# A change to a kernel

A Trainium2 kernel in Tile for eight cores. Each change is traced through the code before it is run; then its result is given, and at the end why.

## The reference

~~~python
import numpy as np
import jax
import jax.numpy as jnp
def _softmax(x, axis=-1):
    return jax.nn.softmax(x, axis=axis)
def _gelu(x):
    return jax.nn.gelu(x, approximate=True)
def _silu(x):
    return jax.nn.silu(x)
def _sigmoid(x):
    return jax.nn.sigmoid(x)
def _layernorm(x, axis=-1, eps=1e-05):
    m = jnp.mean(x, axis=axis, keepdims=True)
    v = jnp.var(x, axis=axis, keepdims=True)
    return (x - m) / jnp.sqrt(v + eps)
def _scatter_add(tgt, idx, src, axis=0):
    return tgt.at[idx].add(src)
def _segment_sum(src, seg, n):
    return jax.ops.segment_sum(src, seg, n)
kernel_name = 'mk_adj_preln_d1_adj_r2_9de3f3'
def setup_float32(seed: int=0):
    np.random.seed(seed)
    _w = jnp.asarray
    def _rec_inputs():
        import jax
        import jax.numpy as jnp
        _gk = jax.random.key(0)
        x = -0.003407 + 1.001 * jax.random.normal(jax.random.fold_in(_gk, 1), (3327, 128), jnp.float32)
        _w = (1.0 + jnp.arange(3327, dtype=jnp.float32)) ** (-0.5)
        _w = _w / _w.mean()
        _pij = jnp.clip(0.00120228 * _w[:, None] * _w[None, :], 0.0, 1.0)
        _a = jax.random.uniform(jax.random.fold_in(_gk, 2), (3327, 3327)) < _pij
        _a = jnp.logical_or(_a, jnp.swapaxes(_a, -1, -2))
        _a = jnp.logical_or(_a, jnp.eye(3327, dtype=bool))
        _af = _a.astype(jnp.float32)
        _af = _af * jax.random.uniform(jax.random.fold_in(_gk, 3), (3327, 3327), jnp.float32, 0.05, 1)
        adj = _af
        return (x, adj)
    x, adj = _rec_inputs()
    def _L0_gnn_setup():
        import jax, jax.numpy as jnp
        import numpy as np
        N = 512
        IN_DIM = 128
        OUT_DIM = 128
        HEADS = 4
        def _gatv2_head(x, A_shape, w1, w2, a, Wlin):
            x1 = x @ w1
            x2 = x @ w2
            E = jax.nn.leaky_relu(x1[:, None, :] + x2[None, :, :], negative_slope=0.01)
            s = E @ a
            s = jnp.tanh(s / 8.0) * 8.0
            s = jnp.exp(s) * A_shape
            s = s / jnp.sum(s, axis=-1, keepdims=True)
            out = s @ x @ Wlin.T
            return jax.nn.leaky_relu(out, negative_slope=0.01)
        key = jax.random.key(0)
        ks = jax.random.split(key, 7)
        x = jax.random.normal(ks[0], (N, IN_DIM), dtype=jnp.float32)
        A_shape = jax.random.uniform(ks[1], (N, N), dtype=jnp.float32)
        w1 = jax.random.normal(ks[2], (HEADS, IN_DIM, OUT_DIM), dtype=jnp.float32)
        w2 = jax.random.normal(ks[3], (HEADS, IN_DIM, OUT_DIM), dtype=jnp.float32)
        a = jax.random.normal(ks[4], (HEADS, OUT_DIM), dtype=jnp.float32)
        Wlin = jax.random.normal(ks[5], (HEADS, OUT_DIM, IN_DIM), dtype=jnp.float32) * (1.0 / np.sqrt(IN_DIM))
        w = jax.random.normal(ks[6], (OUT_DIM * HEADS, OUT_DIM), dtype=jnp.float32)
        return {'x': x, 'A_shape': A_shape, 'w1': w1, 'w2': w2, 'a': a, 'Wlin': Wlin, 'w': w}
    _L0_gnn_all = _L0_gnn_setup()
    _L0_gnn_in = {k: v for k, v in _L0_gnn_all.items() if k in ('w1', 'w2', 'a', 'Wlin', 'w')}
    del _L0_gnn_all
    return {'x': x, 'adj': adj, 'L0_gnn_w1': _L0_gnn_in['w1'], 'L0_gnn_w2': _L0_gnn_in['w2'], 'L0_gnn_a': _L0_gnn_in['a'], 'L0_gnn_Wlin': _L0_gnn_in['Wlin'], 'L0_gnn_w': _L0_gnn_in['w']}
def reference_float32(x, adj, L0_gnn_w1, L0_gnn_w2, L0_gnn_a, L0_gnn_Wlin, L0_gnn_w):
    import jax
    import jax.numpy as jnp
    def _L0_gnn_ref(x, A_shape, w1, w2, a, Wlin, w):
        import jax, jax.numpy as jnp
        import numpy as np
        N = 512
        IN_DIM = 128
        OUT_DIM = 128
        HEADS = 4
        def _gatv2_head(x, A_shape, w1, w2, a, Wlin):
            x1 = x @ w1
            x2 = x @ w2
            E = jax.nn.leaky_relu(x1[:, None, :] + x2[None, :, :], negative_slope=0.01)
            s = E @ a
            s = jnp.tanh(s / 8.0) * 8.0
            s = jnp.exp(s) * A_shape
            s = s / jnp.sum(s, axis=-1, keepdims=True)
            out = s @ x @ Wlin.T
            return jax.nn.leaky_relu(out, negative_slope=0.01)
        heads = [_gatv2_head(x, A_shape, w1[h], w2[h], a[h], Wlin[h]) for h in range(w1.shape[0])]
        return jnp.concatenate(heads, axis=-1) @ w
    h = jnp.maximum(_layernorm(x, axis=-1), 0.0)
    x = x + _L0_gnn_ref(h, adj, L0_gnn_w1, L0_gnn_w2, L0_gnn_a, L0_gnn_Wlin, L0_gnn_w)
    return x
_drawn_inputs = setup_float32
def setup_float32(seed=0):
    import zlib
    import numpy as np
    out = dict(_drawn_inputs(seed))
    spreads = {}
    factors = {}
    for name, (base, spread) in spreads.items():
        noise = np.random.default_rng([zlib.crc32(name.encode()), seed]).standard_normal(out[name].shape)
        drawn = base * np.exp(spread * noise) if base else spread * noise
        out[name] = jnp.asarray(drawn.astype(out[name].dtype))
    for name, factor in factors.items():
        out[name] = (out[name] * factor).astype(out[name].dtype)
    return out
def setup_inputs():
    return {k: jnp.asarray(v).astype(jnp.bfloat16) for k, v in setup_float32(0).items()}
def reference(**inputs):
    out = reference_float32(**{k: v.astype(jnp.float32) for k, v in inputs.items()})
    return jax.tree.map(lambda v: v.astype(jnp.bfloat16), out)
~~~

## The kernel

This version passes the check below. Parts that the changes do not touch are left out, as marked.

~~~python
import concourse.bass as bass
from concourse import mybir
from contextlib import ExitStack
BF = mybir.dt.bfloat16
F16 = mybir.dt.float16
F32 = mybir.dt.float32
I32 = mybir.dt.int32
AF = mybir.ActivationFunctionType
ALU = mybir.AluOpType
AX = mybir.AxisListType
N = 3327
D = 128
H = 4
NG = 108
NX = 31
NA = 104
NU = 8
# ... lines 18 to 24 stand in the diff
NUN = len(UNITS)
def input_shard_spec():
    return {}
def kernel(tc, ins, outs):
    nc = tc.nc
    adj, x = ins["adj"], ins["x"]
    out = outs[0]
    def flat(t, off, ap):
        return bass.AP(t[:, :].tensor, off, ap)
    pid = nc.sync.partition_id()
    with ExitStack() as es:
        P = es.enter_context(tc.sbuf_pool(name="main", bufs=1))
        XH = P.tile([128, NU, D], BF, name="XH")
        AP_ = tc.sbuf_pool(name="adj", bufs=1)
        AP = AP_.__enter__()
        AT = AP.tile([128, 4, NG * NX + 1], BF, name="AT")
        nc.vector.memset(AT[:, :, N:], 0.0)
# ... lines 42 to 44 left out
        nc.scalar.dma_start(out=XH[0:107, 0:4], in_=flat(x, pida * (4 * D), [[NX * D, 107], [1, 4 * D]]))
        e0 = nc.scalar.snap(pida * (4 * D) - (pida // 3) * (NX * D))
        nc.scalar.dma_start(out=XH[107:108, 0:2], in_=flat(x, e0 + 107 * NX * D, [[NX * D, 1], [1, 2 * D]]))
# ... lines 48 to 52 left out
        for c in range(4):
            c0, c1 = ccuts[c], ccuts[c + 1]
# ... lines 55 to 75 left out
        es.enter_context(tc.manual_schedule(engines={eng.PE, eng.Activation, eng.DVE}))
        IDF = P.tile([128, 128], F32, name="IDF")
        ID = P.tile([128, 128], BF, name="ID")
# ... lines 79 to 82 left out
        MK = P.tile([128, 4, 4, 2], F16, name="MK")
        nc.vector.tensor_copy(MK[:], ID16[:].rearrange("p (q x) -> p q x", q=4)[:, :, 0:4].unsqueeze(3).to_broadcast([128, 4, 4, 2]))
        ONE = P.tile([128, 128], F16, name="ONE")
# ... lines 86 to 88 left out
        PI = P.tile([128, 4], F32, name="PI")
        nc.gpsimd.iota(PI[:], pattern=[[128, 4]], base=0, channel_multiplier=1, allow_small_or_imprecise_dtypes=True)
        PX = P.tile([128, 1], I32, name="PX")
        nc.gpsimd.iota(PX[:], pattern=[[0, 1]], base=0, channel_multiplier=1)
        K = P.tile([128, NG, NA], I32, name="K")
        nr = len(RANGES) - 1
        for r in range(nr - 2):
            g0, g1 = RANGES[r], RANGES[r + 1]
            nc.gpsimd.iota(K[:, g0:g1, :], pattern=[[128, g1 - g0], [1, NA]], base=g0 * 128, channel_multiplier=0)
        PX31 = P.tile([128, 1], I32, name="PX31")
        nc.vector.tensor_scalar(out=PX31[:], in0=PX[:], scalar1=31, scalar2=None, op0=ALU.bitwise_and)
        XI = P.tile([128, 1], I32, name="XI")
        XT = P.tile([128, 1], I32, name="XT")
        nc.vector.tensor_scalar(out=XI[:], in0=PX31[:], scalar1=9, scalar2=None, op0=ALU.is_ge)
        for lo in (13, 22):
            nc.vector.tensor_scalar(out=XT[:], in0=PX31[:], scalar1=lo, scalar2=None, op0=ALU.is_ge)
            nc.vector.tensor_tensor(out=XI[:], in0=XI[:], in1=XT[:], op=ALU.add)
        nc.vector.tensor_scalar(out=XI[:], in0=XI[:], scalar1=14, scalar2=None, op0=ALU.logical_shift_left)
        PT5 = P.tile([128, 1], F32, name="PT5")
        nc.vector.tensor_scalar(out=PT5[:], in0=PX31[:], scalar1=5, scalar2=None, op0=ALU.is_ge)
        PT9 = P.tile([128, 1], F32, name="PT9")
        nc.vector.tensor_scalar(out=PT9[:], in0=PX31[:], scalar1=NT - 1, scalar2=None, op0=ALU.is_le)
        PT = P.tile([128, 2], F32, name="PT")
# ... lines 112 to 117 stand in the diff
        FV = P.tile([128, 4], F32, name="FV")
        HT = P.tile([128, OWN + 4, D], F16, name="HT")
        HL = P.tile([128, 4, D], F16, name="HL")
        nc.vector.memset(HL[96:128], 0.0)
        BN = P.tile([128, NU, 6], F32, name="BN")
        MU = P.tile([128, NU], F32, name="MU")
        RS = P.tile([128, NU], F32, name="RS")
        NB = P.tile([128, NU], F32, name="NB")
        T2 = P.tile([128, NU], F32, name="T2")
        VV = P.tile([128, NU], F32, name="VV")
        TI = P.tile([128, NU], I32, name="TI")
        nc.vector.memset(BN[96:128, 4:8], 1.0)
        def stats():
            g_ = slice(0, NG)
            for u in range(NU):
                n = NG if u < 4 else NA
                nc.vector.bn_stats(BN[0:n, u, :], XH[0:n, u, :])
            b = BN[0:NG]
            steps = [
                lambda: nc.vector.tensor_tensor(out=MU[g_], in0=b[:, :, 1], in1=b[:, :, 4], op=ALU.add),
                lambda: nc.vector.tensor_tensor(out=T2[g_], in0=b[:, :, 1], in1=b[:, :, 4], op=ALU.subtract),
                lambda: nc.vector.tensor_tensor(out=VV[g_], in0=b[:, :, 2], in1=b[:, :, 5], op=ALU.add),
                lambda: nc.vector.scalar_tensor_tensor(out=T2[g_], in0=T2[g_], scalar=0.25, in1=T2[g_], op0=ALU.mult, op1=ALU.mult),
                lambda: nc.vector.tensor_scalar(out=VV[g_], in0=VV[g_], scalar1=1.0 / D, scalar2=1e-5, op0=ALU.mult, op1=ALU.add),
                lambda: nc.vector.tensor_tensor(out=VV[g_], in0=VV[g_], in1=T2[g_], op=ALU.add),
                lambda: nc.vector.tensor_scalar(out=TI[g_], in0=VV[g_].bitcast(I32), scalar1=1, scalar2=None, op0=ALU.logical_shift_right),
                lambda: nc.vector.tensor_scalar(out=RS[g_].bitcast(I32), in0=TI[g_], scalar1=-1.0, scalar2=float(0x5F3759DF), op0=ALU.mult, op1=ALU.add)]
            for _ in range(3):
                steps += [
                    lambda: nc.vector.tensor_tensor(out=T2[g_], in0=VV[g_], in1=RS[g_], op=ALU.mult),
                    lambda: nc.vector.scalar_tensor_tensor(out=T2[g_], in0=T2[g_], scalar=-0.5, in1=RS[g_], op0=ALU.mult, op1=ALU.mult),
                    lambda: nc.vector.scalar_tensor_tensor(out=RS[g_], in0=T2[g_], scalar=1.5, in1=RS[g_], op0=ALU.add, op1=ALU.mult)]
            steps.append(lambda: nc.vector.scalar_tensor_tensor(out=NB[g_], in0=MU[g_], scalar=-0.5, in1=RS[g_], op0=ALU.mult, op1=ALU.mult))
# ... lines 151 to 153 left out
        def send_classes():
            for u in range(4):
                nc.scalar.activation(HL[0:NG, u], XH[0:NG, u], AF.Relu, bias=NB[0:NG, u:u + 1], scale=RS[0:NG, u:u + 1])
            with tc.collective(replica_groups=[list(range(8))], shared_outs=[HT[:, 0:OWN]], sems=1) as cc:
                cc.remote_dma_broadcast_einops(HT[:, 0:OWN].rearrange("p (r k) d -> p r (k d)", r=8), HL[:].rearrange("p k d -> p (k d)"), remote_sem=cc.sems[0], repeat="R p f -> S p R f")
                cc.wait_inc(cc.sems[0], 16, acquire=[HT[:, 0:OWN]])
            for r in range(nr - 2, nr):
                g0, g1 = RANGES[r], RANGES[r + 1]
# ... lines 162 to 192 stand in the diff
                nc.tensor.transpose(pt[:, h * D:(h + 1) * D], WL[:, h], ID[:])
            nc.scalar.activation(AV[:], pt[:, 512:516], AF.Copy)
            nc.scalar.activation(A99[:], pt[:, 512:516], AF.Copy, scale=0.99)
            nc.scalar.activation(WLT[:].rearrange("p h d -> p (h d)"), pt[:, 0:512], AF.Copy)
            pb = PS.tile([128, H, D], F32, name="pb")
            for h in range(H):
                nc.tensor.matmul(pb[:, h], lhsT=WL[:, h], rhs=WO[:, h], start=(h == 0), stop=(h == 3))
            nc.scalar.activation(BW[:], pb[:], AF.Copy, scale=0.01)
            p2 = PS.tile([128, 2, H, D], BF, name="p2")
            for k, w in enumerate((W2, W1)):
                for h in range(H):
                    nc.tensor.transpose(p2[:, k, h], w[:, h], ID[:])
            nc.scalar.activation(WT[:], p2[:], AF.Copy)
            p3 = PS.tile([128, 2, H], F32, name="p3")
            for k in range(2):
# ... lines 208 to 278 stand in the diff
            cols, n = grp[k], len(grp[k])
            k0 = cols[0]
            pj = PS.tile([128, 4, 128], F32, name="pj", tag="pj")
# ... lines 282 to 296 stand in the diff
            IT[k] = EP.tile([128, 4, 128], F16, name="IT", tag="IT", bufs=3)
            nc.vector.tensor_copy(JT[k][:, 0:n], pj[:, 0:n])
            nc.scalar.activation(IT[k][:, 0:n], pi[:, 0:n], AF.Copy)
        def score_in(k, h):
            n = len(grp[k])
            if h == 0:
                R[k] = EP.tile([128, H, 4, 128], BF, name="R", tag="R")
            pp = PS.tile([128, 4, 128], F32, name="pp", tag="pp", bufs=3)
            nc.tensor.matmul(pp[:, 0:n], lhsT=W2[:, h], rhs=JT[k][:, 0:n], start=True, stop=False)
            nc.tensor.matmul(pp[:, 0:n], lhsT=W1[:, h], rhs=IT[k][:, 0:n], start=False, stop=True)
            nc.scalar.activation(R[k][:, h, 0:n], pp[:, 0:n], AF.Relu)
        def edge_major(k):
            n, k0 = len(grp[k]), grp[k][0]
            pe = PS.tile([128, 4, 128], F16, name="pe", tag="pe")
            for c in range(n):
                nc.tensor.transpose(pe[:, c], JT[k][:, c], ID16[:])
            nc.scalar.activation(HJ[:, k0:k0 + n], pe[:, 0:n], AF.Copy)
        def scores(k):
            b = k // 2
            if k % 2 == 0:
                SCT[b] = PS.tile([128, 8, H], F32, name="sc", tag="sc", bufs=2)
            last = min(8 * b + 8, NC) - 1
# ... lines 319 to 325 left out
        def weights(b):
            c0, c1 = 8 * b, min(8 * b + 8, NC)
            n = c1 - c0
            TH = EP.tile([128, 8, H], F32, name="TH")
            nc.scalar.activation(TH[:, 0:n], SCT[b][:, 0:n], AF.Tanh, scale=0.125)
            EX = EP.tile([128, 8, H], F32, name="EX")
            nc.scalar.activation(EX[:, 0:n], TH[:, 0:n], AF.Exp, scale=8.0)
            return EX
        def weights_mul(b, EX):
            c0, c1 = 8 * b, min(8 * b + 8, NC)
            n = c1 - c0
            nc.vector.tensor_tensor(out=S[:, c0:c1], in0=EX[:, 0:n].unsqueeze(3).to_broadcast([128, n, H, 2]),
                                    in1=EV[:, c0:c1].unsqueeze(2).unsqueeze(3).to_broadcast([128, n, H, 2]), op=ALU.mult)
        def spread(c0, c1):
            for c in range(c0, min(c1, NC)):
                nc.vector.tensor_tensor(
# ... lines 342 to 355 stand in the diff
                yield nc.vector.max(L[:, 8 * k:8 * k + 8], SLB[:])
                if k < 7:
                    yield nc.vector.match_replace(SLB[:], L[:, 8 * k:8 * k + 8], SLB[:], 0.0)
            yield nc.vector.tensor_tensor(out=L2[:].bitcast(I32), in0=L[:, 32:64].bitcast(I32), in1=XI[:].to_broadcast([128, 32]), op=ALU.bitwise_or)
            yield nc.vector.transpose(LX[:, 0:32], L2[:])
            for xi in range(4):
                nc.vector.transpose(LM[:, xi], LX[:, XOFF[xi]:XOFF[xi] + 32])
            yield nc.vector.tensor_scalar(out=LM[:, 1], in0=LM[:, 1], scalar1=PT5[:], scalar2=None, op0=ALU.mult)
            for k in range(8):
                m = M[:, 8 * k:8 * k + 8] if k < 4 else M2[:, 8 * k - 32:8 * k - 24]
                yield nc.vector.max(m, LM[:])
                if k < 7:
                    yield nc.vector.match_replace(LM[:], m, LM[:], 0.0)
                if k == 3:
                    send(M, CT, DT)
            nc.vector.tensor_scalar(out=FL[:, 0:1], in0=M2[:, 0:1], scalar1=1e-38, scalar2=PT9[:], op0=ALU.is_gt, op1=ALU.mult)
            nc.vector.tensor_reduce(out=FV[:, 0:1], in_=SL[:].rearrange("p (u e) -> p u e", e=8)[:, :, 7], op=ALU.max, axis=AX.X)
            yield
            nc.vector.tensor_scalar(out=FL[:, 1:2], in0=FV[:, 0:1], scalar1=1e-38, scalar2=PM[:], op0=ALU.is_gt, op1=ALU.mult)
            nc.vector.tensor_scalar(out=FV[:, 1:2], in0=L[:, 63:64], scalar1=1e-38, scalar2=PM[:], op0=ALU.is_gt, op1=ALU.mult)
            yield
            nc.vector.tensor_scalar(out=FV[:, 2:3], in0=M2[:, 31:32], scalar1=1e-38, scalar2=PT9[:], op0=ALU.is_gt, op1=ALU.mult)
            nc.vector.tensor_tensor(out=FL[:, 2:3], in0=FV[:, 1:2], in1=FV[:, 2:3], op=ALU.max)
            yield
            nc.vector.tensor_reduce(out=FL[:, 3:4], in_=FL[:, 0:3], op=ALU.max, axis=AX.X)
            yield
        def send(m, ct, dt):
            decode(m[:].bitcast(I32), ct[:], 511)
# ... lines 384 to 390 stand in the diff
                next(steps, None)
                if fill:
# ... lines 393 to 409 stand in the diff
                in0=IA[:].rearrange("p (a t) -> p a t", t=2).unsqueeze(1).to_broadcast([128, c1 - c0, NA // 2, 2]),
                in1=EA[:, c0:c1].unsqueeze(2).to_broadcast([128, c1 - c0, NA // 2, 2]), op=ALU.is_equal)
        ms = merge_steps()
        def rows(c0, c1):
# ... lines 414 to 430 stand in the diff
        for k in range(nk):
# ... lines 432 to 438 stand in the diff
            score_in(k, 3)
            edge_major(k)
            if k >= 1:
# ... lines 442 to 462 stand in the diff
        ZR = P.tile([128, HB], BF, name="ZR")
        nc.gpsimd.memset(ZR[:], 0.0)
        def clear_acc():
            for q in range(4):
                nc.tensor.matmul(acc[q][:, 0:HB], lhsT=ZR[32 * q:32 * q + 32, 0:128], rhs=ZR[32 * q:32 * q + 32], start=True, stop=False, skip_group_check=True)
        MM = P2.tile([128, 5, 32], F32, name="MM")
        CTX = P2.tile([128, 2, 32], F16, name="CTX")
        DTX = tc.dram_tile([2, 4, 32, 32], F16, name="DTX")
        GX = GTT[:].rearrange("p x q t s -> p (x q t s)")[:, 0:16 * 32].rearrange("p (x q s) -> p x q s", x=4, q=4)
        RX = GT[:].rearrange("p q x s -> p (q x s)")[:, 0:128].rearrange("p (q s) -> p q s", q=4)
        HX = GT[:].rearrange("p q x s -> p (q x s)")[:, 512:512 + 4 * D].rearrange("p (x d) -> p x d", x=4)
        OXt = P2.tile([128, NA], BF, name="OX")
        OX = OXt[:]
        XJ = WT[:].rearrange("p k h d -> p (k h d)").bitcast(F16)[:, 0:2 * D].rearrange("p (k d) -> p k d", k=2)
        XE = P2.tile([128, 128], F16, name="XE")
        XRt = P2.tile([128, H, 128], BF, name="XR")
        XR = XRt[:]
        XSOt = P2.tile([128, H, NA], BF, name="XSO")
        XSO = XSOt[:]
        XW = P2.tile([128, H], F32, name="XW")
        XS = P2.tile([128, H, 2], BF, name="XS")
        BV = P2.tile([128, 2], BF, name="BV")
        BR = P2.tile([1, 4], F32, name="BR")
        BI = P2.tile([1, 2], I32, name="BI")
        def extra_columns(m):
            nc.vector.tensor_reduce(out=FV[:, 0:1], in_=m, op=ALU.max, axis=AX.X)
            nc.vector.tensor_scalar(out=FV[:, 0:1], in0=FV[:, 0:1], scalar1=1e-38, scalar2=None, op0=ALU.is_gt)
            nc.vector.tensor_scalar(out=BV[:], in0=PT[:], scalar1=FV[:, 0:1], scalar2=None, op0=ALU.mult)
            pb = PS.tile([128, 2, 128], BF, name="pr", tag="pe")
            for k in range(2):
                nc.tensor.transpose(pb[0:1, k], BV[:, k:k + 1], ID[:])
            nc.vector.tensor_reduce(out=BR[:, 0:2], in_=pb[0:1], op=ALU.max, axis=AX.X)
            nc.vector.tensor_copy(BI[:, 0:1], BR[:, 0:1])
            nc.vector.tensor_scalar(out=BR[:, 3:4], in0=BR[:, 1:2], scalar1=-1.0, scalar2=float(NT), op0=ALU.mult, op1=ALU.add)
            nc.vector.tensor_scalar(out=BI[:, 1:2], in0=BR[:, 3:4], scalar1=float(NT - 1), scalar2=None, op0=ALU.min)
            last = nc.values_load(BI[0:1, 0:1], min_val=0, max_val=NT)
            first = nc.values_load(BI[0:1, 1:2], min_val=0, max_val=NT - 1)
            with tc.If(last > 0):
                send(m, CTX, DTX)
                nc.vector.transpose(MT[:], m)
                ev = MT[:].bitcast(BF).rearrange("p (x t) -> p x t", t=2)[:, :, 1]
                with tc.For_i(first, last) as t:
# ... lines 505 to 511 stand in the diff
                    pj = PS.tile([128, 2, 128], F32, name="xj", tag="pe")
                    for xi in range(4):
                        nc.tensor.matmul(pj[:, 0], lhsT=HX[0:NG, xi], rhs=GX[0:NG, xi], start=(xi == 0), stop=False, skip_group_check=True)
                    for q in range(4):
                        nc.tensor.matmul(pj[:, 1, 32 * q:32 * q + 32], lhsT=HT[0:NA, OWN + q, :], rhs=RX[0:NA, q], start=False, stop=(q == 3), skip_group_check=True)
                    nc.vector.tensor_copy(XJ, pj[:])
                    pp = PS.tile([128, H, 128], F32, name="xp", tag="sc", bufs=2)
                    for h in range(H):
                        nc.tensor.matmul(pp[:, h], lhsT=W2[:, h], rhs=XJ[:, 0], start=(h == 0), stop=False, skip_group_check=True)
                        nc.tensor.matmul(pp[:, h], lhsT=W1[:, h], rhs=XJ[:, 1], start=False, stop=(h == 3), skip_group_check=True)
                    nc.scalar.activation(XR, pp[:], AF.Relu)
                    ph = PS.tile([128, 128], F16, name="xt", tag="pi")
                    nc.tensor.transpose(ph[:], XJ[:, 0], ID16[:])
                    nc.vector.tensor_copy(XE[:], ph[:])
                    po = PS.tile([128, H], F32, name="xs", tag="sc", bufs=2)
# ... lines 527 to 530 left out
                    nc.scalar.activation(XW[:], po[:], AF.Tanh, scale=0.125)
                    nc.scalar.activation(XW[:], XW[:], AF.Exp, scale=8.0)
                    nc.vector.tensor_tensor(out=XS[:], in0=XW[:].unsqueeze(2).to_broadcast([128, H, 2]),
# ... lines 534 to 542 left out
        def by_class(keys):
            nc.vector.tensor_tensor(out=L2[:].bitcast(I32), in0=keys, in1=XI[:].to_broadcast([128, 32]), op=ALU.bitwise_or)
            nc.vector.transpose(LX[:, 0:32], L2[:])
            for xi in range(4):
                nc.vector.transpose(MM[:, 1 + xi], LX[:, XOFF[xi]:XOFF[xi] + 32])
            nc.vector.tensor_scalar(out=MM[:, 2], in0=MM[:, 2], scalar1=PT5[:], scalar2=None, op0=ALU.mult)
        RD = EP.tile([128, 4, H], BF, name="RD", bufs=1)
        RB4 = EP.tile([128, 4, H, NA], F32, name="RB4", bufs=1)
        def total(c):
            for q in range(4):
                nc.tensor.matmul(acc[q][0:NA, HA:HA + H], lhsT=OA[32 * q:32 * q + 32, c, :], rhs=S[32 * q:32 * q + 32, c, :, 0], start=False, stop=(c == NC - 1), skip_group_check=True)
# ... lines 554 to 556 left out
                    nc.vector.reciprocal(RD[0:NA, q], acc[q][0:NA, HA:HA + H])
        def recip(q):
            pb = PS.tile([128, H, NA], F32, name="pb", tag="sc", bufs=2)
            for h in range(H):
                nc.tensor.matmul(pb[:, h], lhsT=RD[0:NA, q, h:h + 1].to_broadcast([NA, 128]), rhs=ID[0:NA, 0:NA], start=(h == 0), stop=(h == 3))
            nc.scalar.activation(RB4[:, q], pb[:], AF.Copy)
        for c in range(NC):
            for q in range(4):
                nc.tensor.matmul(acc[q][:, 0:HA], lhsT=HJ[32 * q:32 * q + 32, c], rhs=SO[32 * q:32 * q + 32, c], start=(c == 0), stop=(c == NC - 1), skip_group_check=True)
# ... lines 566 to 571 stand in the diff
                recip((c - 32) // 2)
                recip((c - 32) // 2 + 1)
        with tc.If(some > 0):
            nc.vector.tensor_copy(MM[:, 0], M2[:])
            nc.vector.memset(FL[:, 0:1], 0.0)
            full = nc.values_load(FI[0:1, 1:2], min_val=0, max_val=1)
            with tc.If(full > 0):
                KF32 = K[:].bitcast(F32).rearrange("p g a -> p (g a)")
                nc.vector.tensor_scalar(out=SO[:].rearrange("p c h a -> p (c h a)")[:, 0:NG * NA], in0=KF32, scalar1=1e-38, scalar2=None, op0=ALU.is_gt, op1=ALU.add, accum_out=FV[:, 1:2])
                nc.vector.tensor_scalar(out=SO[:].rearrange("p c h a -> p (c h a)")[:, 0:NUN * 8], in0=SL[:], scalar1=1e-38, scalar2=None, op0=ALU.is_gt, op1=ALU.add, accum_out=FV[:, 2:3])
                nc.vector.tensor_scalar(out=FL[:, 0:1], in0=FV[:, 1:2], scalar1=FV[:, 2:3], scalar2=PM[:], op0=ALU.not_equal, op1=ALU.mult)
                pf = PS.tile([128, 4], F32, name="pf", tag="pe")
                nc.tensor.matmul(pf[0:1], lhsT=ONE[:, 0:1], rhs=FL[:], start=True, stop=True)
                nc.vector.tensor_scalar(out=FI[:], in0=pf[0:1], scalar1=1.0, scalar2=None, op0=ALU.min)
                left = nc.values_load(FI[0:1, 0:1], min_val=0, max_val=1)
                with tc.If(left > 0):
                    SN = P2.tile([128, NUN * 8], F32, name="SN")
                    Wf = DD[:].rearrange("p c e -> p (c e)").bitcast(F32)
                    for u, (r, q) in enumerate(UNITS):
                        g0, g1, st = RANGES[r], RANGES[r + 1], STEPS[r]
# ... lines 592 to 608 left out
            FM = P.tile([1, 4], I32, name="FM")
# ... lines 610 to 616 left out
            lists = nc.values_load(FM[0:1, 1:2], min_val=1, max_val=5)
# ... lines 618 to 634 left out
        NM, LR, py = {}, {}, {}
# ... lines 636 to 644 left out
            py[q] = PS.tile([128, D], F32, name="py", tag=("pe", "pi")[q % 2])
# ... lines 646 to 661 left out
        for q in range(4):
            dq = nc.sync if q % 2 == 0 else nc.scalar
# ... lines 664 to 670 left out
~~~

## The check

Each version is built for the chip and then run in the instruction-level simulator with its race detector on. The run must end, and the outputs must be finite and agree with the reference within bounds. A version can fail by a data race, a semaphore race, a deadlock, NaN or inf, wrong values, a read of memory that it has not written, or a refusal by the build. The simulator fills memory that was never written with NaN and refuses most reads of bytes that still belong to an earlier tile. Tile gives a tile its slot at its first write; tiles of one tag take their slots in the order in which the code first writes them, while other ready work may be reordered; a deadlock over slots is found when the kernel is built.

## Change 1, to the kernel above

~~~diff
--- before.py
+++ after.py
@@ -18,7 +18,9 @@
 OWN = 32
 NT = 9
 XOFF = (0, 4, 13, 22)
-NC = NX + NT
+TB = 32
+NC = TB + NT
+RA = 4
 RANGES = [0, 3, 9, 18, 27, 39, 54, 72, 90, 108]
 STEPS = [7, 4, 4, 4, 4, 4, 4, 4, 4]
 UNITS = [(r, s) for r in range(len(STEPS)) for s in range(STEPS[r])]
@@ -112,6 +114,11 @@
         nc.vector.tensor_scalar(out=PT[:, 0:1], in0=PX31[:], scalar1=1, scalar2=None, op0=ALU.add)
         nc.vector.tensor_scalar(out=PT[:, 1:2], in0=PX31[:], scalar1=-1, scalar2=NT, op0=ALU.mult, op1=ALU.add)
         nc.vector.tensor_scalar(out=PT[:], in0=PT[:], scalar1=PT9[:], scalar2=None, op0=ALU.mult)
+        PH = P.tile([128, 2], F32, name="PH")
+        PS16 = P.tile([128, 1], I32, name="PS16")
+        nc.vector.tensor_scalar(out=PS16[:], in0=PX[:], scalar1=16, scalar2=None, op0=ALU.bitwise_and)
+        nc.vector.tensor_scalar(out=PH[:, 1:2], in0=PS16[:], scalar1=16, scalar2=None, op0=ALU.is_equal)
+        nc.vector.tensor_scalar(out=PH[:, 0:1], in0=PS16[:], scalar1=0, scalar2=None, op0=ALU.is_equal)
         PM = P.tile([128, 1], F32, name="PM")
         nc.vector.tensor_scalar(out=PM[:], in0=PX31[:], scalar1=NX - 1, scalar2=None, op0=ALU.is_le)
         FL = P.tile([128, 4], F16, name="FL")
@@ -162,31 +169,73 @@
                 nc.gpsimd.iota(K[:, g0:g1, :], pattern=[[128, g1 - g0], [1, NA]], base=g0 * 128, channel_multiplier=0)
         Kb = K[:].bitcast(BF).rearrange("p g (a t) -> p g a t", t=2)
         SL = P.tile([128, NUN * 8], F32, name="SL")
-        with tc.psum_pool(name="ps2", bufs=4) as PS:
-            for r in range(nr):
-                for gb in range(RANGES[r], RANGES[r + 1], 9):
-                    ge = min(gb + 9, RANGES[r + 1])
-                    pk = PS.tile([128, 9, NA], BF, name="pk")
-                    for g in range(gb, ge):
-                        for q in range(4):
-                            nc.tensor.transpose(pk[32 * q:32 * q + 32, g - gb, :], AT[0:NA, q, NX * g:NX * g + 32], ID[0:NA, 0:NA])
-                    nc.scalar.activation(Kb[:, gb:ge, :, 1], pk[:, 0:ge - gb, :], AF.Copy)
-                if r == 0:
-                    send_classes()
-                for s in range(STEPS[r]):
-                    u = UNITS.index((r, s))
-                    nc.vector.max(SL[:, u * 8:u * 8 + 8], K[:].bitcast(F32)[:, RANGES[r]:RANGES[r + 1], s::STEPS[r]])
-        for q in range(4):
-            nc.scalar.activation(HT[0:NA, OWN + q], XH[0:NA, 4 + q], AF.Relu, bias=NB[0:NA, 4 + q:5 + q], scale=RS[0:NA, 4 + q:5 + q])
-        AP_.__exit__(None, None, None)
-        P2 = es.enter_context(tc.sbuf_pool(name="late", bufs=1))
+        SLB = P.tile([128, NUN * 8], F32, name="SLB")
+        L = P.tile([128, 64], F32, name="L")
+        L2 = P.tile([128, 32], F32, name="L2")
+        LX = P.tile([128, 64], F32, name="LX")
+        LM = P.tile([128, 4, 32], F32, name="LM")
+        M = P.tile([128, 32], F32, name="M")
+        M2 = P.tile([128, 32], F32, name="M2")
+        MT = P.tile([128, 32], F32, name="MT")
+        KE0 = P.tile([128, 32], F32, name="KE0")
+        KE = P.tile([128, 48], F32, name="KE")
+        T0 = P.tile([128, 48], I32, name="T0")
+        EA = P.tile([128, 48, 2], F16, name="EA")
+        EV = KE[:].bitcast(BF).rearrange("p (x t) -> p x t", t=2)[:, :, 1]
+        GT = P.tile([128, 4, 32, 32], F16, name="GT")
+        RT = P.tile([128, 4, NC, 32], F16, name="RT")
+        CL = [P.tile([128, 2, 16], F16, name=f"CL{z}") for z in range(2)]
+        DM = [tc.dram_tile([2, 4, 32, 16], F16, name=f"DM{z}") for z in range(2)]
+        NA8 = 8 * sum(STEPS[0:RA])
+        later = []
+        def decode(key, dst, gmask):
+            t0 = P.tile([128, 2, 32], I32, name="dec", tag="dec", bufs=2)[:, :, 0:dst.shape[-1]]
+            nc.vector.tensor_scalar(out=t0[:, 0], in0=key, scalar1=7, scalar2=gmask, op0=ALU.logical_shift_right, op1=ALU.bitwise_and)
+            nc.vector.tensor_scalar(out=t0[:, 1], in0=key, scalar1=127, scalar2=None, op0=ALU.bitwise_and)
+            nc.vector.tensor_copy(dst, t0)
+        def unit(u):
+            r, q = UNITS[u]
+            nc.vector.max(SL[:, u * 8:u * 8 + 8], K[:].bitcast(F32)[:, RANGES[r]:RANGES[r + 1], q::STEPS[r]])
+        def lists(z):
+            part = slice(0, NA8) if z == 0 else slice(NA8, NUN * 8)
+            l0, l1 = L[:, 16 * z:16 * z + 8], L[:, 16 * z + 8:16 * z + 16]
+            nc.vector.max(l0, SL[:, part])
+            nc.vector.match_replace(SLB[:, part], l0, SL[:, part], 0.0)
+            nc.vector.max(l1, SLB[:, part])
+            decode(L[:, 16 * z:16 * z + 16].bitcast(I32), CL[z][:], 127)
+            nc.sync.dma_start(out=DM[z][:].rearrange("c q x s -> (q x) c s"), in_=CL[z][:])
+            d_t, d_o = DM[z][:].tensor, DM[z][:].offset
+            for c0, c1 in ((0, 4), (4, 16)):
+                for code, dst, np_ in ((0, GT, NG), (1, RT, NA)):
+                    dq = nc.gpsimd if (code == 1 and z == 0) else nc.sync
+                    dq.dma_start(out=dst[0:np_, :, 16 * z + c0:16 * z + c1], in_=bass.AP(d_t, d_o + code * 2048 + c0 * 32, [[0, np_], [512, 4], [1, (c1 - c0) * 32]]))
+            nc.vector.match_replace(SLB[:, part], l1, SLB[:, part], 0.0)
+        def edge_keys(z):
+            c0, c1 = (16 * z, 16 * z + 16) if z < 2 else (TB, NC)
+            if z < 2:
+                nc.vector.tensor_scalar(out=KB[:].rearrange("p (h s) -> p h s", h=2), in0=L[:, c0:c1].unsqueeze(1).to_broadcast([128, 2, 16]), scalar1=PM[:], scalar2=None, op0=ALU.mult)
+                nc.vector.transpose(KE0[:], KB[:])
+                k2 = KE0[:].rearrange("p (c h) -> p c h", h=2)
+                nc.vector.tensor_scalar(out=KE[:, c0:c1], in0=k2[:, :, 1], scalar1=PH[:, 1:2], scalar2=None, op0=ALU.mult)
+                nc.vector.scalar_tensor_tensor(out=KE[:, c0:c1], in0=k2[:, :, 0], scalar=PH[:, 0:1], in1=KE[:, c0:c1], op0=ALU.mult, op1=ALU.add)
+            else:
+                nc.vector.transpose(MT[:], M[:])
+                nc.vector.tensor_copy(KE[:, c0:c1], MT[:, 0:NT])
+            nc.vector.tensor_scalar(out=T0[:, c0:c1], in0=KE[:, c0:c1].bitcast(I32), scalar1=127, scalar2=None, op0=ALU.bitwise_and)
+            nc.vector.tensor_copy(EA[:, c0:c1], T0[:, c0:c1].unsqueeze(2).to_broadcast([128, c1 - c0, 2]))
+        def onehot(c0, c1, which=None):
+            for t in which or (GT, RT):
+                np_ = NG if t is GT else NA
+                nc.vector.tensor_scalar(out=t[0:np_, :, c0:c1], in0=t[0:np_, :, c0:c1], scalar1=PI[0:np_, 0:1], scalar2=None, op0=ALU.is_equal)
+        def first_lists():
+            lists(0)
         WAb = P.tile([128, 2, H], BF, name="WAb")
         A99 = P.tile([128, H], BF, name="A99")
         WLT = P.tile([128, H, D], BF, name="WLT")
         BW = P.tile([128, H, D], BF, name="BW")
         AV = P.tile([128, H], BF, name="AV")
         WT = P.tile([128, 2, H, D], BF, name="WT")
-        with tc.psum_pool(name="ps1", bufs=1) as PS:
+        def products(PS):
             pt = PS.tile([128, 1024], BF, name="pt", tag="t")
             nc.tensor.transpose(pt[:, 512:516], A4[:], ID[0:4, 0:4])
             for h in range(H):
@@ -208,71 +257,52 @@
                 for h in range(H):
                     nc.tensor.matmul(p3[:, k, h:h + 1], lhsT=WT[:, k, h], rhs=AV[:, h:h + 1], start=(k == 0 and h == 0), stop=(k == 1 and h == 3), skip_group_check=True)
             nc.scalar.activation(WAb[:], p3[:], AF.Copy, scale=0.01)
-        def decode(key, dst, gmask):
-            t0 = P.tile([128, 2, 32], I32, name="dec", tag="dec", bufs=2)
-            nc.vector.tensor_scalar(out=t0[:, 0], in0=key, scalar1=7, scalar2=gmask, op0=ALU.logical_shift_right, op1=ALU.bitwise_and)
-            nc.vector.tensor_scalar(out=t0[:, 1], in0=key, scalar1=127, scalar2=None, op0=ALU.bitwise_and)
-            nc.vector.tensor_copy(dst, t0[:])
-        SLB = P.tile([128, NUN * 8], F32, name="SLB")
-        SB = (SL, SLB)
-        L = P.tile([128, 64], F32, name="L")
-        L2 = P.tile([128, 32], F32, name="L2")
-        LX = P.tile([128, 64], F32, name="LX")
-        LM = P.tile([128, 4, 32], F32, name="LM")
-        M = P.tile([128, 32], F32, name="M")
-        M2 = P.tile([128, 32], F32, name="M2")
-        MT = P.tile([128, 32], F32, name="MT")
-        KE0 = P.tile([128, 32], F32, name="KE0")
-        KE = P.tile([128, 40], F32, name="KE")
-        T0 = P.tile([128, 40], I32, name="T0")
-        EA = P.tile([128, 40, 2], F16, name="EA")
-        EV = KE[:].bitcast(BF).rearrange("p (x t) -> p x t", t=2)[:, :, 1]
+        KB = P.tile([128, 32], F32, name="KB")
+        with tc.psum_pool(name="ps1", bufs=1) as PS1, tc.psum_pool(name="ps2", bufs=4) as PS:
+            for r in range(nr):
+                for gb in range(RANGES[r], RANGES[r + 1], 9):
+                    ge = min(gb + 9, RANGES[r + 1])
+                    pk = PS.tile([128, 9, NA], BF, name="pk")
+                    for g in range(gb, ge):
+                        for q in range(4):
+                            nc.tensor.transpose(pk[32 * q:32 * q + 32, g - gb, :], AT[0:NA, q, NX * g:NX * g + 32], ID[0:NA, 0:NA])
+                    if gb in (63,):
+                        nc.vector.tensor_copy(Kb[:, gb:ge, :, 1], pk[:, 0:ge - gb, :])
+                    else:
+                        nc.scalar.activation(Kb[:, gb:ge, :, 1], pk[:, 0:ge - gb, :], AF.Copy)
+                if r == 0:
+                    send_classes()
+                units = [UNITS.index((r, q)) for q in range(STEPS[r])]
+                if r < RA:
+                    for u in units:
+                        unit(u)
+                else:
+                    later += units
+                    if r == 7:
+                        onehot(0, 4, (GT,))
+                    for u in later[max(0, len(later) - 8):len(later) - 4] if r < 8 else []:
+                        unit(u)
+                    if r == 7:
+                        onehot(0, 4, (RT,))
+                if r == RA - 1:
+                    first_lists()
+                if r == 6:
+                    products(PS1)
+                    for q in range(4):
+                        nc.scalar.activation(HT[0:NA, OWN + q], XH[0:NA, 4 + q], AF.Relu, bias=NB[0:NA, 4 + q:5 + q], scale=RS[0:NA, 4 + q:5 + q])
+        AP_.__exit__(None, None, None)
+        P2 = es.enter_context(tc.sbuf_pool(name="late", bufs=1))
         OA = P2.tile([128, NC, NA], BF, name="OA")
-        CL = P.tile([128, 2, 32], F16, name="CL")
         CT = P.tile([128, 2, 32], F16, name="CT")
-        DM = tc.dram_tile([2, 4, 32, 32], F16, name="DM")
         DT = tc.dram_tile([2, 4, 32, 32], F16, name="DT")
         GBT = P2.tile([128, 4, NT, 32], F16, name="GBT")
-        GT = P.tile([128, 4, 32, 32], F16, name="GT")
         GTT = P2.tile([128, 4, 4, NT, 32], F16, name="GTT")
-        RT = P.tile([128, 4, NC, 32], F16, name="RT")
         HJ = P2.tile([128, NC, D], F16, name="HJ")
         S = P.tile([128, NC, H, 2], BF, name="S")
         SO = P2.tile([128, NC, H, NA], BF, name="SO")
         PS = es.enter_context(tc.psum_pool(name="ps3", bufs=1))
         EP = es.enter_context(tc.sbuf_pool(name="edge", bufs=2))
-        cuts = [4, 12, 20, 31]
-        pw = PS.tile([128, 4, 128], F32, name="pw", tag="pe")
-        def warm(t, u, n):
-            for _ in range(n):
-                w = t[:].bitcast(BF).rearrange("p (s t) -> p s t", t=2)[:, u:u + 8, 1]
-                nc.tensor.matmul(pw[:].rearrange("p c e -> p (c e)").rearrange("p (m s) -> p m s", s=8), lhsT=ID[:], rhs=w.unsqueeze(1).to_broadcast([128, 64, 8]), start=True, stop=True)
-        for u in range(NUN - 4, NUN - 1):
-            warm(SL, 8 * u, 2)
-        for k in range(4):
-            nc.vector.max(L[:, 8 * k:8 * k + 8], SB[k > 0][:])
-            warm(L, 8 * k, 3)
-            if k < 3:
-                nc.vector.match_replace(SLB[:], L[:, 8 * k:8 * k + 8], SB[k > 0][:], 0.0)
-        decode(L[:, 0:32].bitcast(I32), CL[:], 127)
-        nc.sync.dma_start(out=DM[:].rearrange("c q x s -> (q x) c s"), in_=CL[:])
-        dm_t, dm_o = DM[:].tensor, DM[:].offset
-        for c in range(3):
-            c0, c1 = cuts[c], cuts[c + 1]
-            for half, dst, np_ in ((0, GT, NG), (1, RT, NA)):
-                nc.sync.dma_start(out=dst[0:np_, :, c0:c1], in_=bass.AP(dm_t, dm_o + half * 4096 + c0 * 32, [[0, np_], [1024, 4], [1, (c1 - c0) * 32]]))
         DD = P.tile([128, 2, 512], F16, name="DD")
-        for c in range(2):
-            nc.vector.tensor_tensor(
-                out=DD[:, c].rearrange("p (m s t) -> p m s t", m=16, t=2),
-                in0=CL[:, c].rearrange("p (s t) -> p s t", t=2).unsqueeze(1).to_broadcast([128, 16, 16, 2]),
-                in1=MK[:].rearrange("p x q t -> p (x q) t").unsqueeze(2).to_broadcast([128, 16, 16, 2]), op=ALU.mult)
-        pg = [PS.tile([128, 4, 128], F32, name="pbc", tag=t) for t in ("pj", "pi")]
-        for c in range(2):
-            nc.tensor.matmul(pg[c][:].rearrange("p c e -> p (c e)"), lhsT=ONE[:], rhs=DD[:, c], start=True, stop=True)
-        nc.vector.match_replace(SLB[:], L[:, 24:32], SLB[:], 0.0)
-        nc.vector.tensor_scalar(out=GT[0:NG, :, 0:4], in0=pg[0][0:NG].rearrange("p q (c s) -> p q c s", c=4), scalar1=PI[0:NG, 0:1], scalar2=None, op0=ALU.is_equal)
-        nc.vector.tensor_scalar(out=RT[0:NA, :, 0:4], in0=pg[1][0:NA].rearrange("p q (c s) -> p q c s", c=4), scalar1=PI[0:NA, 0:1], scalar2=None, op0=ALU.is_equal)
         grp = [list(range(k, min(k + 4, NC))) for k in range(0, NC, 4)]
         JT, IT, R, SCT = {}, {}, {}, {}
         def gather(k, fb=False):
@@ -282,15 +312,18 @@
             pi = PS.tile([128, 4, 128], F32, name="pi", tag="pi")
             mm = []
             for c in cols:
-                if c < NX:
-                    mm.append((c, c, GT[0:NG, :, c]))
+                o = pj[:, c - k0].rearrange("p (q s) -> p q s", q=4)
+                if c < TB:
+                    for half in range(2):
+                        sl = slice(16 * half, 16 * half + 16)
+                        mm.append((o[:, :, sl], 2 * (c % 16) + half, GT[0:NG, :, c, sl]))
                 else:
-                    t = c - NX
+                    t = c - TB
                     for xi in range(4):
                         if xi != 1 or t >= 5:
-                            mm.append((c, XOFF[xi] + t, GTT[0:NG, xi, :, t]))
-            for z, (c, xx, g) in enumerate(mm):
-                nc.tensor.matmul(pj[:, c - k0].rearrange("p (q s) -> p q s", q=4), lhsT=HT[0:NG, xx, :], rhs=g, start=(z == 0), stop=(z == len(mm) - 1))
+                            mm.append((o, XOFF[xi] + t, GTT[0:NG, xi, :, t]))
+            for z, (o, xx, g) in enumerate(mm):
+                nc.tensor.matmul(o, lhsT=HT[0:NG, xx, :], rhs=g, start=(z == 0), stop=(z == len(mm) - 1))
             for q in range(4):
                 nc.tensor.matmul(pi[:, 0:n, 32 * q:32 * q + 32], lhsT=HT[0:NA, OWN + q, :], rhs=RT[0:NA, q, k0:k0 + n], start=(q == 0), stop=(q == 3))
             JT[k] = EP.tile([128, 4, 128], F16, name="JT", tag="JT", bufs=3)
@@ -342,14 +375,10 @@
                     out=SO[:, c].rearrange("p h (a t) -> p h a t", t=2),
                     in0=OA[:, c].rearrange("p (a t) -> p a t", t=2).unsqueeze(1).to_broadcast([128, H, NA // 2, 2]),
                     in1=S[:, c].unsqueeze(2).to_broadcast([128, H, NA // 2, 2]), op=ALU.mult)
-        def onehot(c):
-            c0, c1 = cuts[c], cuts[c + 1]
-            for t, np_ in ((GT, NG), (RT, NA)):
-                nc.vector.tensor_scalar(out=t[0:np_, :, c0:c1], in0=t[0:np_, :, c0:c1], scalar1=PI[0:np_, 0:1], scalar2=None, op0=ALU.is_equal)
         def onehot_tail():
             for xi in range(4):
                 nc.vector.tensor_scalar(out=GTT[0:NG, xi], in0=GBT[0:NG], scalar1=PI[0:NG, xi:xi + 1], scalar2=None, op0=ALU.is_equal)
-            nc.vector.tensor_scalar(out=RT[0:NA, :, NX:NC], in0=RT[0:NA, :, NX:NC], scalar1=PI[0:NA, 0:1], scalar2=None, op0=ALU.is_equal)
+            nc.vector.tensor_scalar(out=RT[0:NA, :, TB:NC], in0=RT[0:NA, :, TB:NC], scalar1=PI[0:NA, 0:1], scalar2=None, op0=ALU.is_equal)
         nc.gpsimd.memset(LX[:, 32:64], 0.0)
         def merge_steps():
             for k in range(4, 8):
@@ -384,7 +413,7 @@
             nc.sync.dma_start(out=dt[:].rearrange("c q x s -> (q x) c s"), in_=ct[:])
             dt_t, dt_o = dt[:].tensor, dt[:].offset
             nc.sync.dma_start(out=GBT[0:NG], in_=bass.AP(dt_t, dt_o, [[0, NG], [1024, 4], [1, NT * 32]]))
-            nc.sync.dma_start(out=RT[0:NA, :, NX:NC], in_=bass.AP(dt_t, dt_o + 4096, [[0, NA], [1024, 4], [1, NT * 32]]))
+            nc.sync.dma_start(out=RT[0:NA, :, TB:NC], in_=bass.AP(dt_t, dt_o + 4096, [[0, NA], [1024, 4], [1, NT * 32]]))
         def mix(steps, n, fill):
             fill = list(fill)
             for _ in range(n):
@@ -393,17 +422,6 @@
                     fill.pop(0)()
             for f in fill:
                 f()
-        def edge_keys(tail):
-            if tail:
-                c0, c1 = NX, NC
-                nc.vector.transpose(MT[:], M[:])
-                nc.vector.tensor_copy(KE[:, c0:c1], MT[:, 0:NT])
-            else:
-                c0, c1 = 0, NX
-                nc.vector.transpose(KE0[:], L[:, 0:32])
-                nc.vector.tensor_copy(KE[:, c0:c1], KE0[:, 0:NX])
-            nc.vector.tensor_scalar(out=T0[:, c0:c1], in0=KE[:, c0:c1].bitcast(I32), scalar1=127, scalar2=None, op0=ALU.bitwise_and)
-            nc.vector.tensor_copy(EA[:, c0:c1], T0[:, c0:c1].unsqueeze(2).to_broadcast([128, c1 - c0, 2]))
         def rows_onehot(c0, c1):
             nc.vector.tensor_tensor(
                 out=OA[:, c0:c1].rearrange("p c (a t) -> p c a t", t=2),
@@ -414,17 +432,20 @@
             return [lambda c=c: rows_onehot(c, min(c + 4, c1)) for c in range(c0, c1, 4)]
         def sp(c0, c1):
             return [lambda c=c: spread(c, c + 1) for c in range(c0, c1)]
+        def mx(a, b):
+            return [lambda u=u: unit(u) for u in later[a:b]]
         beside = {
-            0: (7, []),
-            1: (8, [lambda: edge_keys(False), lambda: onehot(1)] + rows(0, 8)),
-            2: (5, rows(8, 16)),
-            3: (5, [lambda: onehot(2)] + rows(16, NX) + sp(0, 2)),
-            4: (10, sp(2, 8)),
-            5: (0, [onehot_tail] + sp(8, 10)),
-            6: (0, [lambda: edge_keys(True), lambda: rows_onehot(NX, NC)] + sp(10, 15)),
-            7: (0, sp(15, 21)),
-            8: (0, sp(21, 24)),
-            9: (0, sp(24, 31)),
+            0: (0, mx(16, 20) + [lambda: lists(1)]),
+            1: (3, []),
+            2: (4, [lambda: edge_keys(0)] + rows(0, 16)),
+            3: (7, sp(0, 4)),
+            4: (6, [lambda: edge_keys(1)] + sp(4, 8)),
+            5: (9, rows(16, 28) + sp(8, 10)),
+            6: (0, [onehot_tail] + rows(28, 32) + sp(10, 14)),
+            7: (0, sp(14, 16) + [lambda: edge_keys(2)] + sp(16, 19)),
+            8: (0, [lambda: rows_onehot(TB, NC)] + sp(19, 23)),
+            9: (0, sp(23, 28)),
+            10: (0, sp(28, 32)),
         }
         nk = len(grp)
         gather(0)
@@ -432,7 +453,13 @@
             score_in(k, 0)
             score_in(k, 1)
             if k == 0:
-                onehot(0)
+                onehot(4, 16)
+                for f in mx(12, 16):
+                    f()
+            if k == 3:
+                onehot(16, 20)
+            if k == 4:
+                onehot(20, 32)
             if k + 1 < nk:
                 gather(k + 1)
             score_in(k, 2)
@@ -442,21 +469,21 @@
                 scores(k - 1)
                 if k % 2 == 0:
                     ex = weights(k // 2 - 1)
-            if k == 5:
+            if k == 7:
                 pf = PS.tile([128, 4], F32, name="pf", tag="pe")
                 nc.tensor.matmul(pf[0:1], lhsT=ONE[:, 0:1], rhs=FL[:], start=True, stop=True)
             mix(ms, *beside[k])
-            if k == 5:
+            if k == 7:
                 FI = P.tile([1, 4], I32, name="FI")
                 nc.vector.tensor_scalar(out=FI[:], in0=pf[0:1], scalar1=1.0, scalar2=None, op0=ALU.min)
-            if k == 7:
+            if k == 9:
                 some = nc.values_load(FI[0:1, 3:4], min_val=0, max_val=1)
             if k >= 1 and k % 2 == 0:
                 weights_mul(k // 2 - 1, ex)
         scores(nk - 1)
-        spread(31, 32)
+        spread(32, 34)
         weights_mul((nk - 1) // 2, weights((nk - 1) // 2))
-        spread(32, NC)
+        spread(34, NC)
         HA = H * NA
         acc = [PS.tile([128, 512], F32, name=f"acc{q}", tag=("pp", "pp", "pp", "pj")[q], bufs=(3, 3, 3, 1)[q]) for q in range(4)]
         HB = HA + H
@@ -505,7 +532,7 @@
                     for xi in range(4):
                         nc.vector.tensor_scalar(out=GX[0:NG, xi], in0=GBT[0:NG, :, bass.ds(t, 1)].rearrange("p q t s -> p (q t) s"), scalar1=PI[0:NG, xi:xi + 1], scalar2=None, op0=ALU.is_equal)
                         nc.vector.tensor_copy(HX[0:NG, xi], HT[0:NG, bass.ds(t + XOFF[xi], 1)].rearrange("p u d -> p (u d)"))
-                    nc.vector.tensor_scalar(out=RX[0:NA], in0=RT[0:NA, :, bass.ds(t + NX, 1)].rearrange("p q t s -> p (q t) s"), scalar1=PI[0:NA, 0:1], scalar2=None, op0=ALU.is_equal)
+                    nc.vector.tensor_scalar(out=RX[0:NA], in0=RT[0:NA, :, bass.ds(t + TB, 1)].rearrange("p q t s -> p (q t) s"), scalar1=PI[0:NA, 0:1], scalar2=None, op0=ALU.is_equal)
                     nc.vector.tensor_scalar(out=T0[:, 0:1], in0=MT[:, bass.ds(t, 1)].bitcast(I32), scalar1=127, scalar2=None, op0=ALU.bitwise_and)
                     nc.vector.tensor_copy(FV[:, 3:4], T0[:, 0:1])
                     nc.vector.tensor_scalar(out=OX, in0=IA[:], scalar1=FV[:, 3:4], scalar2=None, op0=ALU.is_equal)
@@ -566,6 +593,8 @@
             if 4 <= c < 24:
                 total(2 * c - 8)
                 total(2 * c - 7)
+            if c == 24:
+                total(NC - 1)
             if c == 28:
                 reciprocals()
             if c in (32, 36):
~~~

### Trace

1. Hunks, in order.
 - Constants: `TB = 32`, `NC = TB + NT` = 41 (was 40), `RA = 4`.
 - `PH`, `PS16`: new per-partition masks.
 - Main block: list tiles move earlier. `GT`/`RT` are filled from two DRAM tiles `DM[z]` of [2,4,32,16]. New `unit`, `lists`; `edge_keys` and `onehot` are rewritten and moved here. `products(PS)` wraps the old ps1 block.
 - Third hunk: ps1 and ps2 are open together, and the r loop defers units. `warm`, `pw`, `pg`, `cuts` and `SB` go.
 - `gather`: two 16-slot matmuls per column.
 - `onehot_tail`, `send`, fallback: `NX` becomes `TB`.
 - Loop: new `beside`, `pf` at k=7, `some` at k=9, spreads changed, `total(NC - 1)` at c=24.

2. Units. STEPS sum to 7+32 = 39, so SL has 312 columns. `NA8` = 8·(7+4+4+4) = 152, which is units 0..18, all run directly for r<4. `first_lists()` at r=3 reads exactly those. `later` then holds units 19..38. At r=4 the slice is [0:0], at r=5 [0:4], at r=6 [4:8], at r=7 [8:12], and at r=8 it is empty. `mx(12, 16)` runs at k=0 and `mx(16, 20)` in that trip's mix, before `lists(1)`. All 20 run once, and columns 152..311 are written before `SL[:, part]` with z=1 is read.

3. Does the merge read a complete SLB? `beside[0]` has n=0, so the first `next(ms)` comes at k=1. By then both parts of SLB are written by `match_replace`, and the last one removes `l1`. Yes.

4. Layout of the lists. CL[z] holds partition 32q+x, code, 16 slots. DM strides are code 2048, q 512, x 16, so "(q x)" merges as 32·16 = 512. The load starts at `code * 2048 + c0 * 32` and takes (c1-c0)·32 elements: column c carries x=2c in its low 16 slots and x=2c+1 in the high 16. The last element for c1=16 is 511 within q, in bounds. `gather` uses class `2 * (c % 16) + half`, with `sl` matching. At c=31, half=1, the class is 31.

5. Class 31 was not read by the old gather (c<31). Is HT[0:108, 31] finite? Rank 7, k=3 loads rows 31g+31 for g≤106, at most 3317 < 3327, through `XH[0:107, 0:4]`. Row 107 of k=2,3 is not loaded by the printed DMAs; its initialisation is in a left-out line. However, class 10 (rank 2, k=2) over 0:NG used the same XH[107, 2] bytes in the passing gather, and class 11 likewise used XH[107, 3]; all cores run one program. So a NaN there would already have failed the version that passed. The broadcast covers all 32 classes.

6. Do spurious edges of partition x=31 add weight? `edge_keys` multiplies by `PM` (x≤30), so their keys become 0, EV is 0, and the capped-tanh score keeps EX finite. Their weight is 0.

7. Key transposition. KB[32q+x, 16h+s] = L for both h. Block transpose gives KE0[32q+j, x]; `k2[:, :, h]` is x=2c+h. Partitions with j≥16 take k2[...,1] through PH[:,1], the others k2[...,0] through PH[:,0]. This equals GT's (c, half, s). Multiplying by 1.0 or 0.0 and adding 0 is exact in fp32, so index bits survive for real edges. A zero-valued key may be a subnormal, but its high half is 0 either way, so a flushed index only changes a zero weight. KB is defined before the first call.

8. One-hots before gathers. Columns 0..3 are done at r=7, 4..15 at k=0 before gather(1), 16..19 at k=3 before gather(4), 20..31 at k=4 before gather(5). z=1 loads are issued at k=0. Tail: send must precede `onehot_tail` at k=6. Merge yields number 7+1+1+1+15+4 = 29; n sums 3+4+7+6+9 = 29. Send happens on the 19th step, in k=4 (15..20). gather(8) is at k=7. FL[3] is written on step 29 at k=5; pf is at k=7. The order closes.

9. Weights and spreads. 41 columns make 11 groups, `beside` has keys 0..10. weights_mul(b) runs at k=2b+2: S 0..7 at k=2, 8..15 at 4, 16..23 at 6, 24..31 at 8, 32..39 at 10. Spreads: 0..4 at k=3, ..8 at 4, ..10 at 5, ..14 at 6, ..19 at 7, ..23 at 8, ..28 at 9, ..32 at 10; each follows its S. EV: keys z=0 at k=2's mix, z=1 at k=4, tail at k=7, all before the matching multiply. OA: rows 0..15 at k=2, 16..27 at 5, 28..31 at 6, 32..40 at 8. After the loop spread(32, 34), then weights for column 40, then spread(34, 41). None is missing.

10. PSUM space. ps1 has tags t, pb, p2, p3: four banks at up to 2 KiB. ps2 has four buffers of 9·104·2 = 1872 bytes, one bank each. Eight in all. Both pools close before ps3 (pj, pi, pe, pp×3, sc×2 = 8).

11. Accumulation in `gather`. First matmul of the pj bank has start; the Trainium skill's PSUM page says that clears the whole bank's bits in the written quadrants, and later flagless matmuls overwrite where the bit is clear. The half outputs are disjoint columns (4 runs of 16), so nothing adds wrongly; only tail columns accumulate across xi, as intended. `acc`: totals for 0..39 at c=4..23, 40 at c=24, before `reciprocals()` at 28.

12. In-order cycles? At r=7 DVE waits for the z=0 loads, which wait for CL from DVE at r=3; the gpsimd load needs only DM and gpsimd's earlier work, whose send was issued at r=0. ps2 slots are emptied by ACT, or by DVE for gb=63 in r=6, ahead of the r=7 waits. products runs PE and ACT in one consistent order. pf's slot "pe" is read by DVE at k=7 after a mix needing nothing later. No cycle appears.

13. Names and removed parts. `warm`, pw and pg carried no result except the columns 0..3 one-hot, now loaded by DMA. DD remains for the fallback. `lists` is rebound later by `values_load`, after its last call. `t0` as a sliced AP is indexed to [128,16], fitting the key. KE/T0/EA of 48 hold 41. The fallback's left-out lines could name something removed; they are unprinted.

14. Space. NC adds 208 (OA) + 256 (HJ) + 832 (SO) + 256 (RT) bytes, plus under 1 KiB of small tiles; AT's 26792 bytes are far below what P2 takes afterwards.

15. The riskiest new access is the read of HT class 31 with its spurious edges, closed by the `PM` multiply in `edge_keys` and the finite broadcast. Second is the unprinted fallback. No fault was established; the forecast is a pass.

Verdict before the run: it passes the check (chance of passing: 82 in 100).

### Result

The version passed the check.

## Why change 1 passed

A near version gave wrong values:

~~~text
AssertionError: relative error 1.286366e+03 > 2e-2
assert 1286.3662408399937 < 0.02
~~~

From that version to this one (the hunks that bear on the fault; 6 others are left out):

~~~diff
--- before.py
+++ after.py
@@ -422,11 +436,11 @@
             return [lambda u=u: unit(u) for u in later[a:b]]
         beside = {
-            0: (0, mx(12, 16) + [lambda: edge_keys(0)]),
-            1: (0, mx(16, 20) + [lambda: lists(1)] + rows(0, 4)),
-            2: (7, rows(4, 16)),
+            0: (0, mx(16, 20) + [lambda: lists(1)]),
+            1: (3, []),
+            2: (4, [lambda: edge_keys(0)] + rows(0, 16)),
             3: (7, sp(0, 4)),
-            4: (6, [lambda: onehot(20, 32), lambda: edge_keys(1)] + sp(4, 8)),
+            4: (6, [lambda: edge_keys(1)] + sp(4, 8)),
             5: (9, rows(16, 28) + sp(8, 10)),
-            6: (2, rows(28, 32) + sp(10, 14) + [onehot_tail]),
+            6: (0, [onehot_tail] + rows(28, 32) + sp(10, 14)),
             7: (0, sp(14, 16) + [lambda: edge_keys(2)] + sp(16, 19)),
             8: (0, [lambda: rows_onehot(TB, NC)] + sp(19, 23)),
@@ -446,6 +455,10 @@
             if k == 0:
                 onehot(4, 16)
+                for f in mx(12, 16):
+                    f()
             if k == 3:
                 onehot(16, 20)
+            if k == 4:
+                onehot(20, 32)
             if k + 1 < nk:
                 gather(k + 1)
~~~

The place most easily broken is the order of index-to-one-hot conversion against `gather`. Columns 0 to 31 of `GT` and `RT` arrive by DMA as raw codes; only `onehot`, with `op0=ALU.is_equal`, turns them into selectors in place. The trip for k calls `gather(k + 1)`, which reads columns 4(k+1) to 4(k+1)+3, before `mix(ms, *beside[k])`.

The passing version has `if k == 4: onehot(20, 32)` ahead of `gather(k + 1)`, so `gather(5)` reads converted columns 20 to 23.

The near version kept `[lambda: onehot(20, 32), lambda: edge_keys(1)]` in `beside[4]`. At k=4 the matmuls of `gather(5)` were therefore written first and took raw codes as `rhs=g` and as `rhs=RT[0:NA, q, k0:k0 + n]`. Every slot of those four columns then gave its code times the sum of all contracted rows of its `HT` slice instead of one row. `HJ` got large finite values, which fits "relative error 1.286366e+03 > 2e-2". The message names no line, but no other order in that diff breaks a read.

The deciding rule is that Tile tracks each tile's accesses in the order the code writes them: a matmul reads what was last written before it, so a later conversion is merely a write after a read, ordered and silent. Columns 24 to 31 were converted in time even there, before `gather(6)`.

On a chip. No chip run of this version is shown, and a pass in the simulator leaves that open.

The trace in hindsight. The forecast was right. Step 8 decided it: it sets each `onehot` range against the gather that reads it, including "20..31 at k=4 before gather(5)", the very order the near version lacked. One label is false: step 1 calls the hunk that opens ps1 and ps2 together the third, but it is the fourth, since the main block is the third; nothing rests on it. The counts hold on recount: 152 columns for `NA8`, 20 units in `later`, 29 yields against 3+4+7+6+9, 41 columns in 11 groups, eight PSUM banks in each pool phase.

Step 5 rested partly on left-out initialisation of `XH` row 107, and step 13 on unprinted fallback lines; the pass settles the first for these inputs, and of the second that those lines name nothing removed, since they were built too. Whether the fallback arms ran is not shown. Step 15 ranked class 31 as riskiest, though the conversion order was the place that failed nearby.

To carry over. When an in-place conversion is moved among a software-pipelined loop's filler work, check for each column range that it is written before the prefetch call that reads that range in the same trip; a late conversion is ordered, so it shows as wrong values and not as a race.
